# A change to a kernel

A Trainium2 kernel in raw Bass. Each change is traced through the code before it is run; then its result is given, and at the end why.

## The inputs

From the reference program:

~~~python
kernel_name = 'mk_adj_preln_d1_adj_r2_95023a'
_drawn_inputs = setup_inputs
def setup_inputs(seed: int=0):
    np.random.seed(seed)
    _w = jnp.asarray
    def _rec_inputs():
        import jax
        import jax.numpy as jnp
        _gk = jax.random.key(seed)
        x = -1.394e-06 + 0.9999 * jax.random.normal(jax.random.fold_in(_gk, 1), (4096, 256), jnp.float32)
        _a = jax.random.bernoulli(jax.random.fold_in(_gk, 2), 0.000976562, (4096, 4096))
        _a = jnp.logical_or(_a, jnp.swapaxes(_a, -1, -2))
        _a = jnp.logical_or(_a, jnp.eye(4096, dtype=bool))
        adj = _a
        return (x, adj)
    x, adj = _rec_inputs()
    def _L0_gnn_setup():
        import jax, jax.numpy as jnp
        import numpy as np
        import math
        N = 4096
        D_IN = 256
        LOCAL_D = 256
        GLOBAL_D = 256
        key = jax.random.key(seed)
        ks = jax.random.split(key, 16)
        s = 1.0 / math.sqrt(D_IN)
        adj = jax.random.bernoulli(ks[0], 0.01, (N, N))
        adj = adj | jnp.eye(N, dtype=bool)
        return {'adj_matrix': adj, 'x': jax.random.normal(ks[1], (N, D_IN), jnp.float32), 'masked_x': jax.random.normal(ks[2], (N, D_IN), jnp.float32), 'Wlq': jax.random.normal(ks[3], (D_IN, LOCAL_D), jnp.float32) * s, 'Wlk': jax.random.normal(ks[4], (D_IN, LOCAL_D), jnp.float32) * s, 'Wlv': jax.random.normal(ks[5], (D_IN, D_IN), jnp.float32) * s, 'blv': jax.random.normal(ks[6], (D_IN,), jnp.float32) * 0.01, 'Wgq': jax.random.normal(ks[7], (D_IN, GLOBAL_D), jnp.float32) * s, 'Wgk': jax.random.normal(ks[8], (D_IN, GLOBAL_D), jnp.float32) * s, 'Wgv': jax.random.normal(ks[9], (D_IN, D_IN), jnp.float32) * s, 'bgv': jax.random.normal(ks[10], (D_IN,), jnp.float32) * 0.01, 'Wes': jax.random.normal(ks[11], (D_IN, 1), jnp.float32) * s, 'Wev': jax.random.normal(ks[12], (D_IN, D_IN), jnp.float32) * s, 'bev': jax.random.normal(ks[13], (D_IN,), jnp.float32) * 0.01}
    _L0_gnn_all = _L0_gnn_setup()
    _L0_gnn_in = {k: v for k, v in _L0_gnn_all.items() if k in ('masked_x', 'Wlq', 'Wlk', 'Wlv', 'blv', 'Wgq', 'Wgk', 'Wgv', 'bgv', 'Wes', 'Wev', 'bev')}
    del _L0_gnn_all
    return {'x': x, 'adj': adj, 'L0_gnn_masked_x': _L0_gnn_in['masked_x'], 'L0_gnn_Wlq': _L0_gnn_in['Wlq'], 'L0_gnn_Wlk': _L0_gnn_in['Wlk'], 'L0_gnn_Wlv': _L0_gnn_in['Wlv'], 'L0_gnn_blv': _L0_gnn_in['blv'], 'L0_gnn_Wgq': _L0_gnn_in['Wgq'], 'L0_gnn_Wgk': _L0_gnn_in['Wgk'], 'L0_gnn_Wgv': _L0_gnn_in['Wgv'], 'L0_gnn_bgv': _L0_gnn_in['bgv'], 'L0_gnn_Wes': _L0_gnn_in['Wes'], 'L0_gnn_Wev': _L0_gnn_in['Wev'], 'L0_gnn_bev': _L0_gnn_in['bev']}
def setup_inputs(seed=0):
    import zlib
    import numpy as np
    out = dict(_drawn_inputs(seed))
    spreads = {}
    factors = {'L0_gnn_blv': 8.0,
     'L0_gnn_Wgq': 4.893,
     'L0_gnn_Wgk': 5.133,
     'L0_gnn_Wgv': 2.667,
     'L0_gnn_bgv': 8.0,
     'L0_gnn_bev': 64.0}
    for name, (base, spread) in spreads.items():
        noise = np.random.default_rng([zlib.crc32(name.encode()), seed]).standard_normal(out[name].shape)
        drawn = base * np.exp(spread * noise) if base else spread * noise
        out[name] = jnp.asarray(drawn.astype(out[name].dtype))
    for name, factor in factors.items():
        out[name] = (out[name] * factor).astype(out[name].dtype)
    return out
~~~

## The kernel

This version passes the check below. Parts that the changes do not touch are left out, as marked.

~~~python
from contextlib import ExitStack
import concourse.bass as bass
from concourse import mybir
P = 128
F32, F16, U8, I32 = mybir.dt.float32, mybir.dt.float16, mybir.dt.uint8, mybir.dt.int32
ALU, ACT = mybir.AluOpType, mybir.ActivationFunctionType
AX_X = mybir.AxisListType.X
BLOCK = 512
CPB = BLOCK // P
GROUP = 2 * BLOCK
CPG = GROUP // P
H_SCALE = 2.0 ** 10
Q_TOP = 2.0 ** 12
W_SCALE = 2.0 ** 14
V_SCALE = 2.0 ** 10
LN_P_SCALE = 10.397207708399179
EPS = 1e-5
MASKED = 1e9
TINY = 1e-18
def build(nc, x, adj, mxT, mx, WlqT, WlkT, Wlv, blv, WgqT, WgkT, Wgv, bgv, Wes, Wev, bev, out):
    N, D = x.shape
    T = N // P
    NB = N // BLOCK
    NG = N // GROUP
    DC = D // P
    NP = T // 2
    NPER = NP * NG
    PC = 12
    QH = 3
# ... lines 30 to 37 left out
    SCALE = float(D) ** -0.5
    x_groups = x.rearrange("(g j p) d -> g p j d", p=P, j=CPB)
# ... lines 40 to 44 left out
    with ExitStack() as ctx:
# ... lines 46 to 54 left out
        ps_u = psum("ps_u", [P, 2, 2 * D])
        ps_q = psum("ps_q", [P, 2, 2 * D])
        ps_mean = ps_u[:, 0, 0:DC]
        ps_gstep = ps_u[:, 0, 8:8 + DC]
# ... lines 59 to 65 stand in the diff
        v_rows = sb("v_rows", [P, T, 2 * D], F16)
        h_rows = v_rows
        s32 = sb("s32", [P, NS, 2, GROUP])
        xg = s32[:, 3:5].rearrange("p s t k -> p (s t k)").rearrange("p (g j d) -> p g j d", g=XG, j=CPB)
        p_base = sb("p_base", [P, 2 * GROUP])
        p_hl = p_base[:, :].bitcast(F16).rearrange("p (u a k) -> p u a k", u=2, a=2)
        h32 = p_base[:, :].rearrange("p (g j d) -> p g j d", g=2, j=CPB)
# ... lines 73 to 86 left out
        mge = sb("mge", [P, DC, D + 2])
        m_sb = mge[:, :, 0:D]
# ... lines 89 to 92 left out
        mxT_q = sb("mxT_q", [P, 2, DC, P])
        mxT_f = sb("mxT_f", [P, 2, DC, P])
# ... lines 95 to 100 left out
        ident = xm[:, 1, 0, 0:P]
# ... lines 102 to 117 left out
        xbar_bc = m_base[:, D:2 * D].rearrange("p (c d) -> p c d", c=DC)
# ... lines 119 to 137 left out
        cq = sb("cq", [P, 2, 2])
        invc = sb("invc", [P, 4, 2])
        big = sb("big", [P, 2, 2, 2])
# ... lines 141 to 168 left out
        s_hT = [sem(f"s_hT{i}") for i in range(NB)]
# ... lines 170 to 185 left out
        s_mps, s_m = sem("s_mps"), sem("s_m")
# ... lines 187 to 189 left out
        s_xbar, s_xrow, s_gk, s_gstep, s_gev, s_side, s_sidec, s_ges = (
            sem(n) for n in ("s_xbar", "s_xrow", "s_gk", "s_gstep", "s_gev", "s_side", "s_sidec", "s_ges"))
        s_q, s_rowscale, s_cq, s_invc, s_big, s_gsc = (
            sem(n) for n in ("s_q", "s_rowscale", "s_cq", "s_invc", "s_big", "s_gsc"))
        s_qf, s_qs, s_qhi, s_qlo = (sem(n) for n in ("s_qf", "s_qs", "s_qhi", "s_qlo"))
        s_t1, s_t2, s_t4, s_t3, s_tw = (sem(n) for n in ("s_t1", "s_t2", "s_t4", "s_t3", "s_tw"))
        s_t3sum, s_t3hi, s_eye = (sem(n) for n in ("s_t3sum", "s_t3hi", "s_eye"))
# ... lines 197 to 211 left out
        def plain(g, c, b, hl):
            return hT[:, (2 * g + b) * CPB:(2 * g + b + 1) * CPB, hl * DC + c, :]
# ... lines 214 to 217 left out
            return 16 * (count // size + 1)
        def wino(p):
# ... lines 220 to 231 stand in the diff
        WARM_2 = 6
        def rows_done(g):
# ... lines 234 to 240 left out
        def turn_q_bank(t):
            return (ps_u[:, 1, 0:D], ps_x[:, 1, 0:D])[t]
        def turn_keys(g, i, hl):
            k = g * CPB + 2 * i
# ... lines 245 to 249 left out
        def v_bank(n):
            return (ps_u[:, 1], ps_q[:, 1], ps_q[:, 0])[n % 3]
# ... lines 252 to 271 left out
        def _(sp):
            def load_x(g):
                if g >= XG:
                    sp.wait_ge(s_h, CPB * (g - XG + 1))
                    sp.wait_ge(s_bn, CPB * (g - XG + 1))
# ... lines 277 to 280 left out
            def transpose_h(g):
# ... lines 282 to 290 left out
                sp.dma_start_transpose(
                    hT[:, g * CPB:(g + 1) * CPB].rearrange("p k c q -> p (k c) q"),
                    h_rows[:, g * CPB:(g + 1) * CPB].rearrange("p k d -> p (k d)")).then_inc(s_hT[g], 16)
# ... lines 294 to 322 left out
            def load_adj(p):
                if p >= 2:
                    sp.wait_ge(s_bias, 2 * (p - 1))
                n, g = p // NG, p % NG
                sp.dma_start(adj8[:, p % 2], adj_pairs[n][:, :, g * GROUP:(g + 1) * GROUP]).then_inc(s_adj[p % 2], 16)
            def load_mxT_q(n):
                if n == 1:
                    sp.dma_start(mxT_f[:, :, :, :], mxT_pairs[n]).then_inc(s_mxq1, 16)
                    return
                if n >= 2:
                    sp.wait_ge(s_q, n)
                    sp.wait_ge(s_side, 1)
                sp.dma_start(mxT_q[:, :, :, :], mxT_pairs[n]).then_inc(s_mxq, 16)
            def load_mxT_f(n):
                sp.wait_ge(s_side, 1)
                if n >= 1:
                    sp.wait_ge(s_e, n)
                sp.dma_start(mxT_f[:, :, :, :], mxT_pairs[n]).then_inc(s_mxf, 16)
# ... lines 341 to 375 left out
            load_mxT_q(0)
            load_mxT_q(1)
# ... lines 378 to 394 stand in the diff
                if g == 6:
                    sp.dma_start(wgv_sb, cols(Wgv)).then_inc(s_wgv, 16)
                    with nc.allow_non_contiguous_dma(reason="a column of 256 words"):
                        sp.dma_start(mge[:, :, D + 1:D + 2], cols(Wes)).then_inc(s_wgv, 16)
            transpose_q(1)
            load_adj(4)
            for dst, src in ((blv_b, blv), (bev_b, bev), (bgv_b, bgv)):
                sp.dma_start(dst[:, :], src.partition_broadcast(P)).then_inc(s_bc, 16)
            sp.dma_start(wev_sb[:, :, :], cols(Wev)).then_inc(s_wev, 16)
            load_mxT_q(2)
            for p in range(4, NPER + LAG_E + 1):
                if p + 1 < NPER:
                    load_adj(p + 1)
# ... lines 408 to 439 left out
        def _(pool):
            nc.gpsimd.memset(ones16[:, :], 1.0).then_inc(s_const, 1)
            nc.gpsimd.memset(ones32[:, :], 1.0).then_inc(s_const, 1)
            nc.gpsimd.memset(eps_sb[:, :], EPS / H_SCALE ** 2).then_inc(s_const, 1)
# ... lines 444 to 452 stand in the diff
                        k = g * CPB + 2 * i
                        nc.gpsimd.tensor_copy(h_rows[:, k:k + 2, 0:D], h32[:, g % 2, 2 * i:2 * i + 2]).then_inc(s_hhi, 1)
# ... lines 455 to 458 left out
                pool.wait_ge(s_h, CPB * (g + 1))
                nc.gpsimd.tensor_copy(h_rows[:, g * CPB:(g + 1) * CPB, 0:D], h32[:, g % 2]).then_inc(s_hhi, 1)
                pool.wait_ge(s_hhi, rows_done(g))
                nc.gpsimd.tensor_tensor(h_rows[:, g * CPB:(g + 1) * CPB, D:2 * D], h32[:, g % 2],
                                        h_rows[:, g * CPB:(g + 1) * CPB, 0:D], ALU.subtract).then_inc(s_hlo, 1)
# ... lines 464 to 470 left out
            def split(src, hi, lo, done):
                pool.wait_ge(s_tw, step[0])
                nc.gpsimd.tensor_copy(hi, src).then_inc(s_tw, 1)
                step[0] += 1
                pool.wait_ge(s_tw, step[0])
                nc.gpsimd.tensor_tensor(lo, src, hi, ALU.subtract).then_inc(done, 1)
# ... lines 477 to 533 left out
            def mask_bias_first(u):
                pool.wait_ge(s_bias, 1)
                nc.gpsimd.tensor_scalar(bias[:, u].rearrange("p b k -> p (b k)"), adj8[:, 0, u], big[:, 0, 0, u:u + 1],
# ... lines 537 to 543 stand in the diff
            keys_t2(0)
            keys_t4(0)
# ... lines 546 to 574 left out
        def _(act):
            def h_deviation(g, i=0):
                b = g % XG
                tiles = slice(2 * i, 2 * i + 2) if g == 0 else slice(0, CPB)
                act.wait_ge(s_mv, CPB * g + tiles.stop)
                if g == 0 and i == 0:
                    act.wait_ge(s_const, 3)
                if g >= XG:
                    act.wait_ge(s_rs, stat_step(g - XG, 1))
                nc.scalar.activation(sd[:, b, tiles], mv[:, b, tiles, 1], ACT.Sqrt, bias=eps_sb[:, 0:1],
                                     scale=1.0 / H_SCALE ** 2).then_inc(s_sd, 1)
            def h_apply(g, i=0):
                b = g % XG
                act.wait_ge(s_nb, stat_step(g, i))
                if g >= 2:
                    act.wait_ge(s_hlo, rows_done(g - 2))
                if 2 <= g < TP + 2:
                    act.wait_ge(s_tr, 2 * (g - 1))
                for j in range(2 * i, 2 * i + 2) if g in (0, 2) else range(CPB):
                    nc.scalar.activation(h32[:, g % 2, j], xg[:, b, j], ACT.Relu, bias=nb_h[:, b, j:j + 1],
                                         scale=rs_h[:, b, j:j + 1]).then_inc(s_h, 1)
# ... lines 596 to 599 left out
            def q_first(t):
                act.wait_ge(*((s_cq, 1) if t else (s_cq0, 1)))
                at = (A11, A21)[t]
                nc.scalar.activation(f32q[:, at:at + 2], ps_q[:, t, 0:D].rearrange("p (c d) -> p c d", c=DC), ACT.Copy,
                                     scale=cq[:, 0, t:t + 1]).then_inc(s_qf, 1)
            def q_turn_high(t):
                act.wait_ge(s_qtr, t + 1)
                at = (A11, A21)[t]
                nc.scalar.activation(qT[:, 0, at:at + 2], turn_q_bank(t).rearrange("p (c q) -> p c q", c=DC),
                                     ACT.Copy).then_inc(s_qthi, 1)
# ... lines 610 to 614 left out
            def v_high(n):
                act.wait_ge(s_vp, n + 1)
                nc.scalar.activation(v_rows[:, 2 * n:2 * n + 2, 0:D],
                                     v_bank(n).rearrange("p (k d) -> p k d", k=2), ACT.Copy,
                                     scale=V_SCALE / (H_SCALE * W_SCALE)).then_inc(s_vhi, 1)
            def q_scale(n):
                act.wait_ge(s_cq, n + 1)
                act.wait_ge(s_gsc, n + 1)
                if n >= 2:
                    act.wait_ge(s_qlo, n - 1)
                for t, at in ((1, A21), (0, A11)):
                    rows = f32q[:, 4 + at:6 + at] if n == 1 else ps_q[:, t, 0:D].rearrange("p (c d) -> p c d", c=DC)
                    scale = cqs[:, t:t + 1] if n >= QH else cq[:, n % 2, t:t + 1]
                    nc.scalar.activation(f32q[:, at:at + 2], rows, ACT.Copy, scale=scale).then_inc(s_qf, 1)
# ... lines 629 to 636 left out
            def mx_high(n):
# ... lines 638 to 642 left out
                nc.scalar.activation(mx_hl[:, :, 0], mx_rows, ACT.Copy).then_inc(s_mhi, 1)
            def q_high(n):
                if n >= 2:
                    act.wait_ge(s_qT[(n - 1) % 2], q_ready(n - 1))
                if NG * n >= PC:
                    act.wait_ge(s_qs, 4 * (n - PC // NG + 1))
                    nc.scalar.activation(q_hl[:, 0], f32q[:, 1:8], ACT.Copy).then_inc(s_qhi, 1)
                else:
                    act.wait_ge(s_qf, 2 * n + 3)
                    nc.scalar.activation(q4[:, 0], f32q[:, 0:4], ACT.Copy).then_inc(s_qhi, 1)
            q4 = q_hl[:, :, :, :].rearrange("p a f d -> p (a f d)")[:, 0:8 * P].rearrange("p (a f d) -> p a f d", a=2, d=P)
            def mask_bias(u):
                p, t = u // 2, u % 2
                n = p // NG
                if t == 0:
                    act.wait_ge(s_adj[p % 2], ring(p, 2))
                    act.wait_ge(s_big, 2 * n + 2)
                if u == 2:
                    act.wait_ge(s_bias, 2)
                if u >= NBI:
                    v = u - NBI
                    if v % 2 == 0:
                        act.wait_ge(s_o11, v // 2 + 1)
                        act.wait_ge(s_o12, v // 2 + 1)
                    else:
                        act.wait_ge(s_o21, v // 2 + 1)
                        act.wait_ge(s_o22, v // 2 + 1)
                nc.scalar.activation(bias[:, u % NBI].rearrange("p b k -> p (b k)"), adj8[:, p % 2, t], ACT.Identity,
                                     bias=big[:, n % 2, 1, t:t + 1], scale=big[:, n % 2, 0, t:t + 1]
                                     ).then_inc(s_bias, 1)
            def exp_unit(u):
                p, t = u // 2, u % 2
                n, g = p // NG, p % NG
                if u % (2 * NG) == 0:
                    act.wait_ge(s_negm, n + 1)
                    if n == 0:
                        act.wait_ge(s_hlo, rows_done(NB - 1))
                    else:
                        act.wait_ge(s_w, n - 1)
                nc.scalar.activation(s32[:, p % NS, t], s32[:, p % NS, t], ACT.Exp, bias=negm[:, n % 2, t:t + 1],
                                     scale=invc[:, n % 4, t:t + 1], accum_out=psums[:, n % 2, t, g:g + 1]
# ... lines 684 to 688 left out
            def p_high(u):
# ... lines 690 to 703 left out
                nc.scalar.activation(p_rows(u)[:, 0], s32[:, p % NS, t], ACT.Copy).then_inc(s_phi, 1)
            def keys_t3_high(g):
                act.wait_ge(s_t3sum, g + 1)
                nc.scalar.activation(plain(g, 0, 1, 0), ps_q[:, g % 2].rearrange("p (j q) -> p j q", q=P), ACT.Copy
                                     ).then_inc(s_t3hi, 1)
# ... lines 709 to 717 stand in the diff
            h_apply(0, 1)
            q_first(1)
            turn_high(0, 0)
            q_turn_high(0)
# ... lines 722 to 769 stand in the diff
                n = (p + 3) // NG
# ... lines 771 to 782 stand in the diff
                    p_high(u)
                    if u % (2 * NG) == 0:
                        side_exp((p - LAG_E) // NG)
                if p % NG == 2 and 2 <= n < NP:
                    q_high(n)
# ... lines 788 to 799 left out
                if p + 1 < NPER:
                    mask_bias(2 * p + 2)
                if p % NG == 1 and 2 <= n < NP:
                    q_scale(n)
        @block.tensor
        def _(pe):
            def split_product(n, weight, width):
                for t in range(2):
                    first = True
                    for x_half, w_half in ((1, 0), (0, 1), (0, 0)):
                        for c in range(DC):
                            last = nc.tensor.matmul(ps_q[:, t, 0:width], mx_home(n)[:, t, x_half, c], weight[:, w_half, c],
                                                    start=first, stop=x_half + w_half == 0 and c == DC - 1)
                            first = False
                return last
            def project(n, width):
# ... lines 816 to 827 left out
                if n == 2:
                    pe.wait_ge(s_vlo, T // 2 - 1)
                    pe.wait_ge(s_gev, 4)
# ... lines 831 to 835 left out
                    split_product(n, m_hl, width).then_inc(s_q, 1)
                    return
# ... lines 838 to 843 stand in the diff
                    if n == 0 and t == 0:
                        last.then_inc(s_qfirst, 1)
                last.then_inc(s_q, 1)
            def turn_half(g, i):
                pe.wait_ge(s_h, CPB * g + 2 * i + 2)
                bank = turn_bank(g, i)
                for j in range(2):
                    for c in range(DC):
                        last = nc.tensor.matmul(bank[:, (j * DC + c) * P:(j * DC + c + 1) * P],
                                                h32[:, g % 2, 2 * i + j, c * P:(c + 1) * P], ident, start=True, stop=True)
                last.then_inc(s_tr, 1)
            def turn_q(t):
                pe.wait_ge(s_qf, t + 1)
                at = (A11, A21)[t]
                for c in range(DC):
# ... lines 859 to 873 stand in the diff
                return qT[:, n % 2, hl * 4 + f]
            def product(bank, n, g, f, keys, start, stop):
# ... lines 876 to 975 left out
            def keys_t3_sum(g):
# ... lines 977 to 980 left out
                for k, (c, hl) in enumerate(((1, 0), (1, 1), (0, 0), (0, 1))):
                    last = nc.tensor.matmul(ps_q[:, g % 2, :], eye16[:, 1 - c], plain(g, c, 1, hl), start=k == 0,
                                            stop=k == 3)
                last.then_inc(s_t3sum, 1)
            def es_values(n):
# ... lines 986 to 1000 left out
                for t in range(2):
                    for c in range(DC):
                        last = nc.tensor.matmul(ps_q[:, t, 0:D], mxT_f[:, t, c], wev_sb[:, c], start=c == 0,
                                                stop=c == DC - 1)
                last.then_inc(s_e, 1)
            def es_values_end():
                pe.wait_ge(s_o12, NPER)
                for t in range(2):
                    first = True
                    for x_half, w_half in ((1, 0), (0, 1), (0, 0)):
                        for c in range(DC):
                            last = nc.tensor.matmul(ps_v[:, t * D:(t + 1) * D], mx_home(NP - 1)[:, t, x_half, c],
# ... lines 1013 to 1015 left out
                last.then_inc(s_e, 1)
            def v_product(n):
                if n == 0:
                    pe.wait_ge(s_wlo, 1)
                if n >= 3:
                    pe.wait_ge(s_vlo, n - 2)
                k = n // 2
                pe.wait_ge(*keys_ready(k))
                bank = v_bank(n)
                for j in range(2):
                    first = True
                    for h_half, w_half in ((1, 0), (0, 1), (0, 0)):
                        for c in range(DC):
                            last = nc.tensor.matmul(bank[:, j * D:(j + 1) * D], hT[:, 2 * n + j, h_half * DC + c],
                                                    w_hl[:, w_half, c], start=first,
                                                    stop=h_half + w_half == 0 and c == DC - 1)
                            first = False
                last.then_inc(s_vp, 1)
            def mean_columns(g):
                pe.wait_ge(s_hhi, rows_done(g))
                pe.wait_ge(s_hlo, rows_done(g))
                if g == 0:
                    pe.wait_ge(s_qf, 3)
                for kc in range(g * CPB, (g + 1) * CPB):
                    for c in range(DC):
                        for hl in range(2):
                            at = hl * D + c * P
                            last = nc.tensor.matmul(ps_mean[:, c:c + 1], h_rows[:, kc, at:at + P], ones16[:, 0:1],
                                                    start=kc + c + hl == 0, stop=kc == T - 1 and hl == 1,
                                                    skip_group_check=True)
                if g == NB - 1:
                    last.then_inc(s_xbar, 1)
# ... lines 1048 to 1056 stand in the diff
            pe.wait_ge(s_const, 2)
# ... lines 1058 to 1064 stand in the diff
            turn_q(0)
            turn_half(0, 1)
            turn_q(1)
            project(1, D)
# ... lines 1069 to 1074 stand in the diff
                    turn_half(1, 0)
                    turn_half(1, 1)
                    pe.wait_ge(s_wtop, 1)
                    nc.tensor.matmul(ps_norm, ones32[:, :], w_top[:, :], start=True, stop=True).then_inc(s_wsum, 1)
                    mean_columns(0)
# ... lines 1080 to 1096 stand in the diff
            for ic in range(DC):
                for c in range(DC):
# ... lines 1099 to 1105 stand in the diff
            for p in range(4, NPER + LAG_V + 1):
                es = p % NG == 3 and 0 <= (p - 11) // NG < NP - 2
                if p < PC:
                    for t in range(2):
                        for b in range(2):
                            if p == PC - 2 and t:
# ... lines 1112 to 1119 stand in the diff
                    old = p - 1
                    if p < NPER:
# ... lines 1122 to 1153 left out
                if p == 6:
                    pe.wait_ge(s_nrm, 2)
                    pe.wait_ge(s_vlo, T // 2)
                    nc.tensor.matmul(ps_u[:, 1, 0:2], ones32[:, :], nrm[:, :], start=True, stop=True).then_inc(s_nsum, 1)
                n = p // NG + 1
                if p % NG == 0 and 2 <= n < NP:
                    project(n, D + 2)
        @block.vector
# ... lines 1162 to 1168 stand in the diff
                    dve.wait_ge(s_x[b], 16 * (g // XG + 1))
                for j in tiles:
                    nc.vector.bn_stats(st6[:, b, j], xg[:, b, j]).then_inc(s_bn, 1)
                for j in tiles:
                    dve.wait_ge(s_bn, CPB * g + j + 1)
                    nc.vector.bn_aggr(mv[:, b, j], st6[:, b, j]).then_inc(s_mv, 1)
            def h_scales(g, i=0):
                b = g % XG
                tiles = slice(2 * i, 2 * i + 2) if g == 0 else slice(0, CPB)
                dve.wait_ge(s_sd, stat_step(g, i))
                if g >= XG:
                    dve.wait_ge(s_h, CPB * (g - XG + 1))
                nc.vector.reciprocal(rs_h[:, b, tiles], sd[:, b, tiles]).then_inc(s_rs, 1)
                dve.wait_ge(s_rs, stat_step(g, i))
                dve.wait_ge(s_mv, CPB * g + tiles.stop)
                nc.vector.scalar_tensor_tensor(nb_h[:, b, tiles], mv[:, b, tiles, 0], -1.0, rs_h[:, b, tiles], ALU.mult,
                                               ALU.mult).then_inc(s_nb, 1)
# ... lines 1186 to 1189 left out
            def q_first(t):
# ... lines 1191 to 1194 left out
                nc.vector.tensor_scalar(rclamp[:, t:t + 1], rmax[:, t:t + 1], TINY, 2.0 / Q_TOP, ALU.max, ALU.mult
# ... lines 1196 to 1208 left out
            def q_rows(n):
                k = scale_steps(n)
                dve.wait_ge(s_q, n + 1)
                rows = ps_q[:, :, 0:D]
                if n == 1:
                    dve.wait_ge(s_qf, 3)
                    rows = f32q[:, 4:8].rearrange("p (t c) d -> p t (c d)", t=2)
                nc.vector.tensor_reduce(rmax[:, ::-1] if n == 1 else rmax[:, :], rows, AX_X, ALU.max,
                                        apply_absolute_value=True).then_inc(s_rowscale, 1)
                if n >= QH:
                    dve.wait_ge(s_mu, n - QH + 1)
                    nc.vector.tensor_tensor(gs_es[:, n % 4], ps_q[:, :, D:D + 2],
                                            mu[:, n % 4, :, 0:1].broadcast_to([P, 2, 2]), ALU.mult).then_inc(s_gsc, 1)
                elif n == 2:
                    nc.vector.tensor_copy(gs_es[:, n % 4], ps_q[:, :, D:D + 2]).then_inc(s_gsc, 1)
                else:
                    dve.sem_inc(s_gsc, 1)
                dve.wait_ge(s_rowscale, k + 1)
                if n >= QH:
                    nc.vector.tensor_tensor(rtrue[:, :], rmax[:, :], mu[:, n % 4, :, 0], ALU.mult).then_inc(s_rowscale, 1)
                    k += 1
                    dve.wait_ge(s_rowscale, k + 1)
                rows_top = rtrue if n >= QH else rmax
                nc.vector.tensor_scalar(rclamp[:, :], rows_top[:, :], TINY, 2.0 / Q_TOP, ALU.max, ALU.mult
                                        ).then_inc(s_rowscale, 1)
                dve.wait_ge(s_rowscale, k + 2)
                nc.vector.tensor_scalar(cq[:, n % 2].bitcast(I32), rclamp[:, :].bitcast(I32), 0x7F800000, 0x7F800000,
                                        ALU.bitwise_and, ALU.bitwise_xor).then_inc(s_rowscale if n >= QH else s_cq, 1)
                if n >= QH:
                    dve.wait_ge(s_rowscale, k + 3)
                    nc.vector.tensor_tensor(cqs[:, :], cq[:, n % 2], mu[:, n % 4, :, 0], ALU.mult).then_inc(s_cq, 1)
                nc.vector.tensor_scalar(rpow[:, :].bitcast(I32), rclamp[:, :].bitcast(I32), 0x7F800000, None,
                                        ALU.bitwise_and).then_inc(s_rowscale, 1)
            def q_row_scales(n):
                dve.wait_ge(s_rowscale, scale_steps(n + 1))
                nc.vector.tensor_scalar(invc[:, n % 4], rpow[:, :], 0.5 / H_SCALE, None, ALU.mult).then_inc(s_invc, 1)
# ... lines 1245 to 1251 stand in the diff
                    side_top(n)
            def weight_tops():
                dve.wait_ge(s_gev, 4)
                dve.wait_ge(s_wgv, 32)
                nc.vector.tensor_reduce(nrm[:, 0:1], mge[:, :, :].rearrange("p c d -> p (c d)"), AX_X, ALU.max,
# ... lines 1257 to 1260 left out
            def weight_scales():
                dve.wait_ge(s_nsum, 1)
                nc.vector.tensor_scalar(ncl[:, :], ps_u[:, 1, 0:2], TINY, 2.0 ** -13, ALU.max, ALU.mult).then_inc(s_ncl, 1)
# ... lines 1264 to 1269 left out
                nc.vector.tensor_scalar(unw[:, :], npow[:, :], 0.25, None, ALU.mult).then_inc(s_unw, 1)
            def weights_low():
                dve.wait_ge(s_mwhi, 1)
                nc.vector.scalar_tensor_tensor(m_hl[:, 1], mge[:, :, :], nscale[:, 0:1], m_hl[:, 0], ALU.mult, ALU.subtract
                                               ).then_inc(s_mwlo, 1)
            def wev_low():
                dve.wait_ge(s_wvhi, 1)
                nc.vector.scalar_tensor_tensor(wev_hl[:, 1], wev_sb[:, :, :], nscale[:, 1:2], wev_hl[:, 0], ALU.mult,
                                               ALU.subtract).then_inc(s_wvlo, 1)
            def mx_scale(n):
# ... lines 1280 to 1283 left out
                nc.vector.tensor_scalar(mcl[:, :], mmax[:, :], TINY, 2.0 ** -13, ALU.max, ALU.mult).then_inc(s_mcl, 1)
# ... lines 1285 to 1394 left out
            def local_rows(n):
# ... lines 1396 to 1401 left out
                for t in range(2):
                    dve.wait_ge(s_c2, 2 * n + t + 1)
                    nc.vector.scalar_tensor_tensor(t_rows(n)[:, t], ps_u[:, n % 2, t * D:(t + 1) * D], r_u[:, t:t + 1],
                                                   r12[:, t], ALU.mult, ALU.add).then_inc(s_c1, 1)
# ... lines 1406 to 1409 left out
            def es_rows(n):
# ... lines 1411 to 1413 left out
                for t in range(2):
                    dve.wait_ge(s_r, 4 * n + 2 * t + 2)
                    scale = wes[:, t:t + 1] if n >= QH else w3[:, t, 1:2]
# ... lines 1417 to 1426 left out
            def v_low(n):
                dve.wait_ge(s_vhi, n + 1)
                nc.vector.scalar_tensor_tensor(
                    v_rows[:, 2 * n:2 * n + 2, D:2 * D], v_bank(n).rearrange("p (k d) -> p k d", k=2),
                    V_SCALE / (H_SCALE * W_SCALE), v_rows[:, 2 * n:2 * n + 2, 0:D], ALU.mult, ALU.subtract
                    ).then_inc(s_vlo, 1)
# ... lines 1433 to 1436 left out
            def w_scales():
                dve.wait_ge(s_wsum, 1)
                nc.vector.tensor_scalar(w_cl[:, :], ps_norm, TINY, 2.0 ** -13, ALU.max, ALU.mult).then_inc(s_wcl, 1)
# ... lines 1440 to 1444 left out
            def w_low():
                dve.wait_ge(s_whi, 1)
                nc.vector.scalar_tensor_tensor(w_hl[:, 1], wlv_sb, w_scale[:, 0:1], w_hl[:, 0], ALU.mult, ALU.subtract
                                               ).then_inc(s_wlo, 1)
                dve.wait_ge(s_wcl, 2)
                nc.vector.tensor_scalar(v_unit[:, :], w_pow[:, :], W_SCALE / 2 / V_SCALE, None, ALU.mult
                                        ).then_inc(s_vunit, 1)
            def out_pair(k):
                if k % 2 == 0:
                    out11(k // 2)
                    out21(k // 2)
                else:
                    out12(k // 2)
                    out22(k // 2)
            h_stats(0, 0)
            h_scales(0, 0)
            h_stats(0, 1)
            q_first(0)
            h_scales(0, 1)
            q_first(1)
            h_stats(1)
# ... lines 1466 to 1468 left out
            h_scales(1)
            q_turn_low(1)
            h_stats(2)
# ... lines 1472 to 1524 stand in the diff
                    dve.wait_ge(s_gstep, 2)
                    for k in range(2):
                        nc.vector.tensor_copy(gs_es[:, k], ps_side[:, k]).then_inc(s_sidec, 1)
                    dve.wait_ge(s_bc, 48)
                    nc.vector.tensor_tensor(gv_b[:, :], ps_gv, bgv_b[:, :], ALU.add).then_inc(s_gev, 1)
# ... lines 1530 to 1532 left out
                if p == 7:
                    dve.wait_ge(s_gev, 5)
                    nc.vector.tensor_tensor(gv_b[:, :], gv_b[:, :], blv_b[:, :], ALU.subtract).then_inc(s_gev, 1)
                    nc.vector.tensor_tensor(bev_b[:, :], bev_b[:, :], blv_b[:, :], ALU.subtract).then_inc(s_gev, 1)
# ... lines 1537 to 1542 left out
                if p < PC:
                    if p == 4:
                        row_max(0)
                    if low and u:
# ... lines 1547 to 1559 stand in the diff
                        q_rows(m)
# ... lines 1561 to 1569 stand in the diff
                        keys_t3_low(1)
                    if project:
                        q_row_scales(m)
# ... lines 1573 to 1660 left out
def kernel(x, adj, L0_gnn_masked_x, L0_gnn_Wlq, L0_gnn_Wlk, L0_gnn_Wlv, L0_gnn_blv, L0_gnn_Wgq, L0_gnn_Wgk,
# ... lines 1662 to 1666 left out
    N, D = mx.shape
# ... lines 1668 to 1691 left out
~~~

## The check

Each version is built for the chip and then run in the instruction-level simulator with its race detector on. The run must end, and the outputs must be finite and agree with the reference within bounds. A version can fail by a data race, a semaphore race, a deadlock, NaN or inf, wrong values, a read of memory that it has not written, or a refusal by the build. The simulator fills memory that was never written with NaN and refuses most reads of bytes that still belong to an earlier tile.

## Change 1, to the kernel above

~~~diff
--- before.py
+++ after.py
@@ -59,7 +59,6 @@
         ps_side = ps_u[:, 0, 16:24].rearrange("p (n t a) -> p n t a", n=2, t=2)
         ps_gv = ps_u[:, 0, D:2 * D]
         ps_xrow = ps_gv
-        ps_pro = ps_u[:, 1]
         ps_norm = ps_x[:, 0, D:D + 1]
         hT = sb("hT", [P, T, 2 * DC, P], F16)
         hW = sb("hW", [P, NG, 3, 2, BLOCK], F16)
@@ -220,12 +219,8 @@
             return PC <= p < NPER
         def low_on_dve(u):
             return u // 2 + LAG_E < PC - 2
-        V_AT = {2: (0, 1, 2), 3: (3, 4), 4: (5,), 5: (6, 7), 6: (8,), 7: (9, 10), 8: (11, 12), 9: (13, 14, 15)}
-        V_OUT_AT = {4: (0, 1, 2), 5: (3, 4), 6: (5, 6, 7), 7: (8,)}
-        BIAS_AT = {4: (2, 3), 5: (4,), 6: (5,), 7: (6,)}
-        OUT_AT = {5: (2,), 6: (3,), 7: (4,)}
-        X_AT = {1: (4, 5), 2: (6,), 4: (7,)}
-        Q1_AT = 7
+        V_AT = {2: (0, 1, 2), 3: (3, 4), 4: (5, 6), 5: (7, 8), 6: (9, 10), 7: (11, 12)}
+        X_AT = {1: (4, 5), 2: (6, 7)}
         HALVES = 3
         TP = 2
         WARM = 8
@@ -378,17 +373,17 @@
             load_x(1)
             sp.dma_start(wlv_sb, cols(Wlv)).then_inc(s_wlv, 16)
             load_x(2)
+            load_adj(0)
             load_x(3)
-            load_adj(0)
             for g in range(NB):
                 if g >= TP:
                     transpose_h(g)
                 if g == 1:
                     load_adj(1)
-                if g in (4, 5):
-                    load_adj(g - 2)
                 for k in X_AT.get(g, ()):
                     load_x(k)
+                if g in (3, 4):
+                    load_adj(g - 1)
                 if g == 5:
                     for dst, src in ((wgq_t, WgqT), (wgk_t, WgkT)):
                         sp.dma_start(dst, cols(src)).then_inc(s_wg, 16)
@@ -444,9 +439,15 @@
             pool.wait_ge(s_const, 2)
             nc.gpsimd.affine_select(ident, ones32[:, :], pattern=[[-1, P]], compare_op=ALU.is_equal, fill=0.0, base=0,
                                     channel_multiplier=1).then_inc(s_const, 1)
+            def big_first():
+                for i, sign in enumerate((1.0, -1.0)):
+                    nc.gpsimd.tensor_scalar(big[:, 0, i], cq[:, 0], sign * MASKED * H_SCALE, None, ALU.mult
+                                            ).then_inc(s_big, 1)
             def h_low(g):
                 if g < HALVES:
                     for i in range(2):
+                        if g == 0 and i == 1:
+                            big_first()
                         pool.wait_ge(s_h, CPB * g + 2 * i + 2)
                         if g == 0:
                             pool.wait_ge(s_cq, 1)
@@ -537,7 +538,7 @@
                                         big[:, 0, 1, u:u + 1], ALU.mult, ALU.add).then_inc(s_bias, 1)
             for g in range(NB):
                 h_low(g)
-                if g == 2:
+                if g == 0:
                     mask_bias_first(1)
             q_low(1)
             keys_t1(0)
@@ -709,9 +710,9 @@
             act.dma_start(wk_t, WlkT.rearrange("(c p) d -> p c d", p=P)).then_inc(s_wqk, 16)
             act.dma_start(xg[:, 0, 2:4], x_groups[0][:, 2:4]).then_inc(s_x[0], 16)
             h_deviation(0, 0)
-            act.wait_ge(s_mps, 1)
-            nc.scalar.activation(m_sb, ps_pro.rearrange("p (c d) -> p c d", c=DC), ACT.Copy,
-                                 scale=SCALE).then_inc(s_m, 1)
+            for c in range(DC):
+                act.wait_ge(s_mps, c + 1)
+                nc.scalar.activation(m_sb[:, c], ps_u[:, 1 - c, 0:D], ACT.Copy, scale=SCALE).then_inc(s_m, 1)
             h_apply(0, 0)
             h_deviation(0, 1)
             q_first(0)
@@ -722,48 +723,53 @@
             h_deviation(1)
             turn_high(0, 1)
             q_turn_high(1)
+            mask_bias(0)
             h_apply(1)
             h_deviation(2)
             q_keep()
             turn_high(1, 0)
             turn_high(1, 1)
             h_apply(2, 0)
-            h_apply(2, 1)
             act.wait_ge(s_wscale, 1)
             nc.scalar.activation(w_hl[:, 0], wlv_sb, ACT.Copy, scale=w_scale[:, 0:1]).then_inc(s_whi, 1)
+            h_apply(2, 1)
             h_deviation(3)
-            mask_bias(0)
             h_apply(3)
             h_deviation(4)
-            for g in range(4, NB):
-                h_apply(g)
-                if g == 4:
-                    for n in V_OUT_AT[g]:
-                        v_high(n)
-                if 4 < g < NB - 1:
-                    h_deviation(g + 1)
-                if g == 5:
-                    for n in V_OUT_AT[g]:
-                        v_high(n)
-                for u in BIAS_AT.get(g, ()):
-                    mask_bias(u)
-                if g == 4:
-                    h_deviation(g + 1)
-                if g == Q1_AT:
-                    q_scale(1)
-                    q_high(1)
-                if g >= 6:
-                    for n in V_OUT_AT[g]:
-                        v_high(n)
+            v_high(0)
+            h_apply(4)
+            v_high(1)
+            v_high(2)
+            h_deviation(5)
+            mask_bias(2)
+            h_apply(5)
+            mask_bias(3)
+            v_high(3)
+            v_high(4)
+            h_deviation(6)
+            h_apply(6)
+            mask_bias(4)
+            v_high(5)
+            h_deviation(7)
+            h_apply(7)
+            v_high(6)
+            mask_bias(5)
+            q_scale(1)
+            q_high(1)
             act.wait_ge(s_const, 4)
             for k in range(2):
                 nc.scalar.activation(eye16[:, k], ident, ACT.Copy, scale=1.0 - 2.0 * k).then_inc(s_eye, 1)
+            v_high(7)
+            v_high(8)
+            mask_bias(6)
+            v_high(9)
+            v_high(10)
             mask_bias(7)
-            for n in V_AT[NB - 1]:
-                v_high(n)
-            for n in V_AT[NB]:
-                v_high(n)
+            v_high(11)
+            v_high(12)
             mask_bias(8)
+            v_high(13)
+            v_high(14)
             for p in range(4, NPER + LAG_E):
                 if p < NPER:
                     mask_bias(2 * p + 1)
@@ -771,12 +777,9 @@
                 u = 2 * (p - LAG_E)
                 live = 0 <= u < 2 * NPER
                 if p == 4:
-                    for k in V_AT[9][0:2]:
-                        v_high(k)
+                    v_high(T // 2 - 1)
                     exp_unit(0)
                     p_high(0)
-                    for k in V_AT[9][2:6]:
-                        v_high(k)
                     side_exp(0)
                 if live and u:
                     exp_unit(u)
@@ -838,6 +841,8 @@
                 src = mxT_f if n == 1 else mxT_q
                 for t in range(2):
                     for c in range(DC):
+                        if n == 0 and t == 0:
+                            pe.wait_ge(s_m, c + 1)
                         bank = ps_u[:, 0, t * D:(t + 1) * D] if n == 1 else ps_q[:, t, 0:width]
                         last = nc.tensor.matmul(bank, src[:, t, c], mge[:, c, 0:width], start=c == 0,
                                                 stop=c == DC - 1)
@@ -859,15 +864,16 @@
                     last = nc.tensor.matmul(turn_q_bank(t)[:, c * P:(c + 1) * P], f32q[:, at + c], ident, start=True,
                                             stop=True)
                 last.then_inc(s_qtr, 1)
-            def side_scores():
+            def side_scores(n):
                 pe.wait_ge(s_gev, 4)
                 pe.wait_ge(s_wgv, 32)
-                for n, src in ((0, mxT_q), (1, mxT_f)):
-                    for t in range(2):
-                        for c in range(DC):
-                            last = nc.tensor.matmul(ps_side[:, n, t], src[:, t, c], mge[:, c, D:D + 2], start=c == 0,
-                                                    stop=c == DC - 1)
-                last.then_inc(s_side, 1)
+                src = (mxT_q, mxT_f)[n]
+                for t in range(2):
+                    for c in range(DC):
+                        last = nc.tensor.matmul(ps_side[:, n, t], src[:, t, c], mge[:, c, D:D + 2], start=c == 0,
+                                                stop=c == DC - 1)
+                if n:
+                    last.then_inc(s_side, 1)
             def q_form(n, f, hl):
                 if NG * n >= PC:
                     return qT[:, n % 2, hl * 7 + f - 1]
@@ -1048,9 +1054,9 @@
             def weight_product(left, right):
                 for ic in range(DC):
                     for c in range(DC):
-                        last = nc.tensor.matmul(ps_pro[:, ic * D:(ic + 1) * D], left[:, c, ic * P:(ic + 1) * P],
+                        last = nc.tensor.matmul(ps_u[:, 1 - ic, 0:D], left[:, c, ic * P:(ic + 1) * P],
                                                 right[:, c], start=c == 0, stop=c == DC - 1)
-                last.then_inc(s_mps, 1)
+                    last.then_inc(s_mps, 1)
             def keep_busy(count):
                 for _ in range(count):
                     nc.tensor.matmul(ps_w[:, 0:P], ones32[:, :], ones32[:, :], start=True, stop=True)
@@ -1058,7 +1064,6 @@
             keep_busy(WARM)
             pe.wait_ge(s_wqk, 32)
             weight_product(wq_t, wk_t)
-            pe.wait_ge(s_m, 1)
             project(0, D)
             pe.wait_ge(s_const, 4)
             turn_half(0, 0)
@@ -1069,6 +1074,8 @@
             for b in range(1, NB):
                 if b > TP:
                     mean_columns(b - 1)
+                if b == NB - 1:
+                    mean_columns(b)
                 for t in range(2):
                     classic((b - 1) // 2, t, (b - 1) % 2)
                 if b == 1:
@@ -1080,17 +1087,13 @@
                 if b == TP:
                     mean_columns(b - 1)
                 if b == NB - 1:
-                    v_product(V_AT[b][0])
-                    mean_columns(b)
-                for n in V_AT.get(b, ())[b == NB - 1:]:
+                    pe.wait_ge(s_eye, 2)
+                    pe.wait_ge(s_gev, 3)
+                    for c in range(DC):
+                        last = nc.tensor.matmul(ps_xrow[:, c * P:(c + 1) * P], xbar_bc[:, c], ident, start=True, stop=True)
+                    last.then_inc(s_xrow, 1)
+                for n in V_AT.get(b, ()):
                     v_product(n)
-            pe.wait_ge(s_eye, 2)
-            pe.wait_ge(s_gev, 3)
-            for c in range(DC):
-                last = nc.tensor.matmul(ps_xrow[:, c * P:(c + 1) * P], xbar_bc[:, c], ident, start=True, stop=True)
-            last.then_inc(s_xrow, 1)
-            for n in V_AT[NB]:
-                v_product(n)
             for t in range(2):
                 classic(3, t, 1)
             pe.wait_ge(s_gk, DC)
@@ -1099,7 +1102,10 @@
                     last = nc.tensor.matmul(ps_gstep[:, ic:ic + 1], wgq_t[:, c, ic * P:(ic + 1) * P],
                                             gk[:, c:c + 1], start=c == 0, stop=c == DC - 1)
             last.then_inc(s_gstep, 1)
-            side_scores()
+            v_product(13)
+            side_scores(0)
+            v_product(14)
+            side_scores(1)
             for c in range(DC):
                 last = nc.tensor.matmul(ps_gv, xbar_bc[:, c], wgv_sb[:, c], start=c == 0, stop=c == DC - 1)
             last.then_inc(s_gstep, 1)
@@ -1112,8 +1118,8 @@
                                 keys_t3_sum(b)
                             classic(p, t, b)
                             p_times_v(p, 8 * t + 4 * b, 8 * t + 4 * b + 4)
-                            for k in V_AT.get(NB + p - 3, ())[4 * t + 2 * b:4 * t + 2 * b + 2]:
-                                v_product(k)
+                            if p == 4 and t + b == 0:
+                                v_product(T // 2 - 1)
                     if es:
                         es_values((p - 11) // NG)
                 else:
@@ -1162,7 +1168,7 @@
         def _(dve):
             def h_stats(g, i=0):
                 b = g % XG
-                tiles = range(2 * i, 2 * i + 2) if g == 0 else range(CPB)
+                tiles = range(2 * i, 2 * i + 2) if g in (0, 3) else range(CPB)
                 if g == 0 and i == 0:
                     dve.wait_ge(s_x0_half, 16)
                 else:
@@ -1245,7 +1251,7 @@
                 dve.wait_ge(s_cq, n + 1)
                 if n >= 2:
                     dve.wait_ge(s_bias, 2 * NG * (n - 1))
-                for i, sign in enumerate((1.0, -1.0)):
+                for i, sign in enumerate((1.0, -1.0)[:2 * min(n, 1)]):
                     nc.vector.tensor_scalar(big[:, n % 2, i], cq[:, n % 2], sign * MASKED * H_SCALE, None, ALU.mult
                                             ).then_inc(s_big, 1)
                 if n >= 2:
@@ -1472,53 +1478,59 @@
             w_tops()
             h_scales(2)
             q_row_scales(0)
+            h_stats(3, 0)
             turn_low(1, 0)
             w_scales()
             turn_low(1, 1)
-            h_stats(3)
+            h_stats(3, 1)
             w_low()
             h_scales(3)
             h_stats(4)
             out11(0)
             h_scales(4)
             out21(0)
+            v_low(0)
+            h_stats(5)
             out_pair(1)
-            for g in range(4, NB):
-                if 4 < g < NB - 1:
-                    h_scales(g + 1)
-                for k in OUT_AT.get(g, ()):
-                    out_pair(k)
-                if g == Q1_AT:
-                    q_rows(1)
-                    q_row_scales(1)
-                for n in V_OUT_AT[g]:
-                    v_low(n)
-                if g == 4:
-                    h_stats(5)
-                    h_scales(5)
-                if g + 2 < NB:
-                    h_stats(g + 2)
+            h_scales(5)
+            v_low(1)
+            v_low(2)
+            h_stats(6)
+            out_pair(2)
+            h_scales(6)
+            v_low(3)
+            v_low(4)
+            h_stats(7)
+            out_pair(3)
+            h_scales(7)
+            v_low(5)
+            q_rows(1)
+            q_row_scales(1)
+            v_low(6)
+            out_pair(4)
+            v_low(7)
+            v_low(8)
             out_pair(5)
+            v_low(9)
+            v_low(10)
             dve.wait_ge(s_xbar, 1)
             nc.vector.tensor_scalar(xbarT[:, :], ps_mean, 1.0 / (N * H_SCALE), None, ALU.mult).then_inc(s_gev, 1)
             dve.wait_ge(s_gev, 1)
             for c in range(DC):
                 nc.vector.tensor_scalar(xbar_bc[:, c], ones32[:, :], xbarT[:, c:c + 1], None, ALU.mult).then_inc(s_gev, 1)
-            for n in V_AT[NB - 1][0:1]:
-                v_low(n)
             out_pair(6)
-            for n in V_AT[NB - 1][1:]:
-                v_low(n)
+            v_low(11)
             dve.wait_ge(s_wg, 32)
             dve.wait_ge(s_xrow, 1)
             for c in range(DC):
                 nc.vector.tensor_tensor_reduce(out=gk_junk[:, c], in0=ps_xrow, in1=wgk_t[:, c], scale=SCALE, scalar=0.0,
                                                op0=ALU.mult, op1=ALU.add, accum_out=gk[:, c:c + 1]).then_inc(s_gk, 1)
+            v_low(12)
             dve.wait_ge(s_gstep, 1)
             nc.vector.tensor_copy(mge[:, :, D:D + 1], ps_gstep.rearrange("p (c a) -> p c a", a=1)).then_inc(s_gev, 1)
             out_pair(7)
-            for n in V_AT[NB]:
-                v_low(n)
+            v_low(13)
+            v_low(14)
             for p in range(4, NPER + LAG_E):
                 n = p // NG - 1
                 if p == 4:
@@ -1547,13 +1559,10 @@
                         p_low(u)
                     out11(p)
                     if p == 4:
-                        for k in V_AT[9][0:2]:
-                            v_low(k)
+                        v_low(T // 2 - 1)
                     out12(p)
                     if p == 4:
                         p_low(0)
-                        for k in V_AT[9][2:4]:
-                            v_low(k)
                     if step == 3:
                         mx_scale((p + 5) // NG)
                     if project:
@@ -1561,9 +1570,6 @@
                     if low:
                         p_low(u + 1)
                     out21(p)
-                    if p == 4:
-                        for k in V_AT[9][4:6]:
-                            v_low(k)
                     out22(p)
                     if p == PC - 2:
                         keys_t3_low(0)
~~~

### Trace

1. The diff, hunk by hunk.
- `ps_pro` goes. `weight_product` writes `ps_u[:, 1 - ic, 0:D]` and increments `s_mps` per `ic`; ACT copies per `c` with `s_m` per copy; `project(0)` waits `s_m` inside.
- `V_AT` and `X_AT` change; the other tables go.
- SP: `load_adj(0)` precedes `load_x(3)`; adj 2 and 3 load at g = 3 and 4; x 7 loads at g = 2.
- Pool: `big_first` writes `big[:, 0]`; `mask_bias_first(1)` moves to g = 0.
- ACT: order rewritten by hand. `mask_bias(0)` moves ahead of `h_apply(1)`.
- PE: `mean_columns(7)` and the xrow product move inside b = 7; `side_scores` is split around v 13 and 14; v 15 is at p = 4.
- DVE: `h_stats(3)` in halves; q_row_scales(0) no longer writes `big`; order rewritten.

2. Weight product. ic = 0 lands in `ps_u[:, 1, 0:D]`, ic = 1 in `ps_u[:, 0, 0:D]`. ACT waits `s_mps` 1, reads bank 1, then waits 2 and reads bank 0. PE writing bank 0 during ACT's read of bank 1 touches different banks, which the Trainium skill's PSUM page permits. `m_sb[:, c]` is [P, 256], as is the source. Each group is complete before its increment: both c are inside `ic`.

3. Does PE read `mge` early? In `project(0)`, t = 0, c = 0 waits `s_m` 1, and c = 1 waits 2. At t = 1 both are held. `project(1)` later writes `ps_u[:, 0]`; ACT's read of it ended at `s_m` 2, already waited for. The removed `pe.wait_ge(s_m, 1)` also guarded the first use of bank 1 by `turn_q(0)`; that follows the wait for 2. No other waiter of `s_m` or `s_mps` is printed.

4. `big_first`. The i = 0 pass executes `pool.wait_ge(s_cq, 1)` before i = 1 calls it. `cq[:, 0, 0]` is signalled on `s_cq0` and `cq[:, 0, 1]` on `s_cq`, both by DVE, whose queue is strict FIFO, so the later completion covers the earlier one. The operands are [P, 2] SBUF fp32, legal on GpSimd, which already runs `tensor_scalar` here.

5. `s_big` now has two producers. For n = 0 the DVE slice is `[:0]`, empty; for n = 1 it is `[:2]`. ACT waits 2n+2: 2, then 4. Could DVE's n = 1 increments satisfy the wait for 2? They follow `h_scales(7)`, thus `h_deviation(7)` on ACT, which stands after `mask_bias(0)`. They also come after `h_apply(2)`, which waits `s_hlo` of group 0, incremented by Pool after `big_first`. The increments are ordered.

6. `mask_bias_first(1)` reads `big` written by Pool itself. GpSimd instructions are not a barrier between cores, but it waits `s_bias` 1, and ACT's `mask_bias(0)` waited `s_big` 2 first. Deadlock there? ACT reaches `mask_bias(0)` after group 0's turns and q turns, needing only group 0 data and adj 0. SP issues adj 0 before the loop; `xg` holds 4096 words, so XG = 4 and loads 0 to 3 do not wait. Pool's wait for 1 ends. The `s_bias` order is ACT 1, Pool 2, then u = 2 waits 2.

7. Adj slots. adj 2 overwrites slot 0 at `s_bias` 2, after u = 0 and 1. adj 3 waits 4, after u = 2, 3. ACT needs adj 1 for these, issued at g = 1. adj 3 is needed by `mask_bias(6)`, after `h_apply(7)`. SP waiting for 4 at g = 4 needs ACT past `h_apply(5)`: x 5 is loaded at g = 1, and `s_hlo` of group 3 does not need SP.

8. x loads. x 6 waits `s_h` 12, x 7 waits 16; both groups 2 and 3 were loaded before the loop. `transpose_h(3)` stands behind x 7 in SP. `h_apply(3)` needs no transpose of 3. ACT's earlier v products come after it, so no cycle.

9. `h_stats(3, 0)` and `(3, 1)` cover j = 0,1 and 2,3. `s_bn` ends at 16 and `h_deviation(3)` waits `s_mv` 16. `h_stats(5)` and later stand after the matching `h_scales(g - 4)`.

10. V products: 0–2, 3–4, 5–6, 7–8, 9–10, 11–12, then 13, 14, 15; sixteen, in order, on ACT and DVE too. v 3 needs `s_vlo` 1: `v_low(0)` waits `v_high(0)`, before `h_apply(4)`. `v_high(2)` precedes `h_deviation(5)`, while DVE waits in `h_scales(5)` after `v_low(0)`; v 2 needs no `s_vlo`. v 4 needs `v_low(1)`, after `h_scales(5)`; ACT meets `v_high(4)` after h_deviation(5) and `h_apply(5)`. v 5 needs 3, and `v_low(2)` precedes `h_scales(6)`. ACT needs v 5 before `h_deviation(7)`; DVE has passed `v_low(2)`. v 6 needs `v_low(3)`, before `h_scales(7)`. All progress.

11. Bias against output. Pair 2 needs u = 3; ACT emits it after `h_apply(5)`, whose scales precede pair 2. Pair 4 needs u = 5, after `v_high(6)`, and v 6 needs only four lows. Pair 6 needs u = 7, after `v_high(10)`; v 10 needs `s_vlo` 8. NBI is left out. Trying 2, the tightest rotation: u = 4 needs pair 3, ahead of `h_scales(7)`; u = 6 needs pair 5, after `v_low(8)`, and `v_high(8)` precedes it; u = 8 needs pair 7, which needs v 12, already high. No cycle.

12. b = 7 on PE. Means 6 and 7 run, then classic(3, t, 0), then xrow waits `s_eye` 2 and `s_gev` 3. DVE needs lows 9 and 10 first; these products are in b = 6. Eye copies need only `q_scale(1)`. Xrow writes the mean's bank after `s_gev` 3, by which the mean has been read. v 11 then needs low 8. Pair 6 writes slot 3 of `s32`, which aliases `xg`; DVE has passed `s_xbar`, requiring `s_hlo` of all groups, so h_apply's `xg` reads are over.

13. Tail. v 13 uses `ps_q[:, 1]`, v 14 `ps_q[:, 0]`, side scores `ps_u[:, 0]`. `side_scores(0)` waits `s_gev` 4, after DVE's gstep read. The DVE copy of `ps_side` still waits `s_gstep` 2, after both calls. v 15 needs `s_vlo` 13, from `v_low(12)`; it follows classic(4, 0, 0). `v_low(15)` then precedes `p_low(0)`. `project(2)` waits 15 lows, covering 13 and 14.

14. Weighing. The riskiest new access is Pool's write of `big[:, 0]`, closed by `pool.wait_ge(s_cq, 1)` in the i = 0 pass and by ACT's `s_big` wait. The remaining risk is in unprinted waits and aliases. The forecast is that the version passes.

Verdict before the run: it passes the check (chance of passing: 80 in 100).

### Result

The version passed the check. It also gave the right result on a Trainium2 chip.

## Why change 1 passed

A near version failed with a data race:

~~~text
PsumBankConflict: PSUM bank conflict (core 0): Activation READ(ps_u) and the earlier PE WRITE(ps_u) both use PSUM bank 5, partitions 0-31, and nothing orders them: the earlier instruction is PE instruction #12 and engine Activation is only synchronized with PE instructions through #10.
Prior Instruction I-3371 :  PE Matmult out=[dt.float32@ps_u_set+768:[[1024, 128], [1, 256]]] in=[dt.float32@pT_base_set+768:[[3072, 128], [1, 256]], dt.float32@pT_base_set+384:[[3072, 128], [1, 128]]] start_tensor_calc=False stop_tensor_calc=True tile_size=(128, 128) tile_position=(0, 0)  update:S[s_mps]++1
[cut]
~~~

From that version to this one:

~~~diff
--- before.py
+++ after.py
@@ -60,5 +60,4 @@
         ps_gv = ps_u[:, 0, D:2 * D]
         ps_xrow = ps_gv
-        ps_pro = ps_u[:, 1]
         ps_norm = ps_x[:, 0, D:D + 1]
         hT = sb("hT", [P, T, 2 * DC, P], F16)
@@ -714,5 +713,5 @@
             for c in range(DC):
                 act.wait_ge(s_mps, c + 1)
-                nc.scalar.activation(m_sb[:, c], ps_pro[:, c * D:(c + 1) * D], ACT.Copy, scale=SCALE).then_inc(s_m, 1)
+                nc.scalar.activation(m_sb[:, c], ps_u[:, 1 - c, 0:D], ACT.Copy, scale=SCALE).then_inc(s_m, 1)
             h_apply(0, 0)
             h_deviation(0, 1)
@@ -1056,5 +1055,5 @@
                 for ic in range(DC):
                     for c in range(DC):
-                        last = nc.tensor.matmul(ps_pro[:, ic * D:(ic + 1) * D], left[:, c, ic * P:(ic + 1) * P],
+                        last = nc.tensor.matmul(ps_u[:, 1 - ic, 0:D], left[:, c, ic * P:(ic + 1) * P],
                                                 right[:, c], start=c == 0, stop=c == DC - 1)
                     last.then_inc(s_mps, 1)
~~~

The easiest place to break is the head of PE and ACT work. The PE increments `s_mps` after each `ic`, and ACT starts copying after `act.wait_ge(s_mps, c + 1)`, while the PE is still on the next product. Only the bank choice keeps them apart: `ps_u[:, 1 - ic, 0:D]` on PE and `ps_u[:, 1 - c, 0:D]` on ACT. Each middle index of `ps_u` holds 2 * D = 512 fp32, one 2 KiB bank, so ACT reads one bank while the PE writes the other.

In the near version both halves lay in `ps_pro = ps_u[:, 1]`. The message shows it. Eight `keep_busy(WARM)` matmuls and two for `ic` = 0 make PE #10, as far as ACT was synchronized. PE #12 is the last matmul of `ic` = 1, and its output at `ps_u_set+768` is the upper half of that bank. Likely the ACT read is the c = 0 copy, since the second copy waits for #12's own increment. Disjoint columns did not help. The rule is in the message and on the Trainium skill's PSUM page: two engines must not touch one bank and quadrant at the same time.

`project(0)` waits for `s_m` at `c + 1` before each first use of an `mge` slice, which replaces the removed single wait.

The trace in hindsight. The forecast was right, and step 2 decided it: it compared the banks of the overlapping PE write and ACT read, the exact fault of the near version.

Step 1 says that `mean_columns(7)` moves inside b = 7. That is false: the old code already called `mean_columns(b)` under `if b == NB - 1:`, after the classic products and `v_product(V_AT[b][0])`. The change only moves it ahead of them within b = 7, and the forecast does not rest on this.

Step 6, "needing only group 0 data and adj 0", is false: `h_deviation(1)` stands before `mask_bias(0)` and waits `s_mv` 8, so group 1 is needed too. It is harmless, since `load_x(1)` precedes `load_adj(0)`.

Step 12, "Eye copies need only `q_scale(1)`", is false: `q_high(1)` with `s_qf` 5 and `act.wait_ge(s_const, 4)` also stand before them.

Step 11 tried a guessed NBI of 2. Steps 4 and 12 lean on left-out lines for the `s_cq0` write and NS. The pass settles the deadlock doubts for the simulator, and the chip run gave right values.

To carry over. When a semaphore is split so that a reader starts on the first part of a PSUM result while the PE writes the next, check that the parts lie in different banks; disjoint columns of one bank still conflict.
